# A change to a kernel

A Trainium2 kernel in raw Bass. Each change is traced through the code before it is run; then its result is given, and at the end why.

## The inputs

From the reference program:

~~~python
kernel_name = 'mk_lm_tower_d2_tok_ids768_r4_b6f0ea'
~~~

The reference program's inputs, by name, type and shape:

~~~text
x: int32 [32, 128]
L0_tok_wte: float32 [50257, 192]
L0_tok_W_proj: float32 [512, 192]
L0_tok_ln_w: float32 [192]
L0_tok_ln_b: float32 [192]
L0_tok_W_val: float32 [512, 192]
L0_tok_W_out: float32 [192, 512]
L0_tok_trace0: float32 [8, 64, 64]
L0_attn_W_qkv: float32 [192, 576]
L0_attn_b_qkv: float32 [576]
L0_ffn_Ws: float32 [192, 8]
L0_ffn_bs: float32 [8]
L0_ffn_W1: float32 [8, 192, 768]
L0_ffn_b1: float32 [8, 768]
L0_ffn_W2: float32 [8, 768, 192]
L0_ffn_b2: float32 [8, 192]
L1_attn_Wqk: float32 [16, 192, 192]
L1_attn_Wvk: float32 [16, 12, 192]
L1_ffn_w1: float32 [192, 768]
L1_ffn_b1: float32 [768]
L1_ffn_w2: float32 [768, 192]
L1_ffn_b2: float32 [192]
L1_ffn_router_w: float32 [192, 3]
L1_ffn_router_b: float32 [3]
L1_ffn_w_down: float32 [3, 192, 8]
L1_ffn_w_up: float32 [3, 8, 192]
~~~

## The kernel

This version passes the check below. Parts that the changes do not touch are left out, as marked.

~~~python
from contextlib import ExitStack
import numpy as np
import concourse.bass as bass
from concourse import mybir
P = 128
SEQS, S, D = 32, 128, 192
TOK = SEQS * S
DA, DB = 128, D - 128
DB1 = DB + 1
HEADS0, PH = 8, 64
EXPERTS, F0 = 8, 768
FC = F0 // P
TILES = TOK // P + EXPERTS - 1
HEADS, HO = 16, D // 16
PAIRS = HEADS // 2
LOW, RANK = 3, 8
RD = LOW * RANK + LOW
GS = 4
GROUPS = SEQS // GS
GT = GS * S
# ... lines 21 to 27 stand in the diff
ACT = mybir.ActivationFunctionType
X = mybir.AxisListType.X
def wait(eng, sem, count):
    if isinstance(count, int) and count <= 0:
        return
    assert isinstance(count, int) or count.min_val > 0
    eng.wait_ge(sem, count)
def qa_col(q):
    return slice(q, q + 1) if isinstance(q, int) else bass.ds(q, 1)
def live(step, lag, n, first=0):
# ... lines 38 to 47 left out
class Region:
    def __init__(self, tensor, size):
        self.tensor, self.size, self.at = tensor, size, 0
    def again(self, at=0):
        r = Region(self.tensor, self.size)
        r.at = at
        return r
    def take(self, *shape):
        n = int(np.prod(shape))
        assert self.at + n <= self.size, (self.at, n, self.size)
        v = self.tensor[:, self.at:self.at + n]
        self.at += n
        if len(shape) == 1:
            return v
        names = "abcd"[:len(shape)]
        return v.rearrange(f"p ({' '.join(names)}) -> p {' '.join(names)}", **dict(zip(names, shape)))
    def view(self, *shape):
        return self.again().take(*shape)
class Shared:
    pass
# ... lines 68 to 80 stand in the diff
        k.rd = keep.take(SEQS, RD)
        k.up = keep.take(D)
        k.b1 = keep.take(FC)
        k.ident = keep.take(P)
        k.pmax = keep.take(SEQS)
        k.slot = keep.take(SEQS).bitcast(U32)
        k.tile_expert = keep.take(TILES).bitcast(I32)
# ... lines 88 to 97 stand in the diff
        k.paced = k.sem("paced")
        k.started = k.sem("started")
# ... lines 100 to 110 stand in the diff
    tok, tok2 = k.rows.view(SEQS, D), k.H
    w = k.work.again()
    nrm = w.take(4, D + 1)
    st, mv, ve, rs = w.take(4, 6), w.take(4, 2), w.take(4, 1), w.take(4, 1)
    t_ = k.turned.again()
    nta, ntb = t_.take(SEQS, S + 1), t_.take(SEQS, S + 1)
    zeros = k.wide.again().take(D)
    sem = k.sem
# ... lines 119 to 124 left out
    with nc.Block() as block:
        @block.sync
        def _(sp):
            sp.dma_start(k.ids, A["ids"]).then_inc(ids_in, 16)
            sp.dma_start(k.ident, A["ident"]).then_inc(ident_in, 16)
            sp.wait_ge(zeros_set, 1)
            sp.dma_start(k.sorted_x.rearrange("(t p) d -> p t d", p=P),
                         zeros.unsqueeze(1).to_broadcast([P, TILES, D])).then_inc(k.zero_filled, 16)
            for g in range(GROUPS):
                sp.wait_ge(landed, GS * (g + 1))
                sp.dma_start(tok2[0:S - 2, GS * g:GS * (g + 1), :], tok[2:S, GS * g:GS * (g + 1), :]
                             ).then_inc(shift_dma[g % 2], 16)
                sp.wait_ge(shift_dma[g % 2], 16 * (g // 2 + 1))
                sp.sem_inc(shifted, GS)
            sp.wait_ge(k.zero_filled, 16)
        @block.gpsimd
        def _(pool):
# ... lines 142 to 149 left out
            for s in range(SEQS + 1):
                if s + 3 < SEQS:
                    gather(s + 3)
                if s < SEQS:
                    pool.wait_ge(tok_dma[s % 4], 16 * (s // 4 + 1))
                    pool.sem_inc(landed, 1)
                if s >= 1:
# ... lines 157 to 159 left out
                    pool.tensor_tensor(ve[:, r, :], mv[:, r, 1:2], k.eps, ALU.add).then_inc(eps_in, 1)
# ... lines 161 to 189 left out
        def _(pe):
            pe.wait_ge(ident_in, 16)
            pe.wait_ge(preset, 6)
            for t, j, _ in steps(pe, SEQS, 1, 4):
                if live(t, 1, SEQS):
                    r, b = (j - 1) % 4, k.bank[(j - 1) % 2]
                    first, last = isinstance(t, int) and t == 1, isinstance(t, int) and t == SEQS
# ... lines 197 to 206 left out
        def _(act):
            act.wait_ge(preset, 6)
            for t, j, _ in steps(act, SEQS, 0, 4):
                act.wait_ge(turned_in, t + 1)
                act.copy(nta[:, t, 1:S + 1], k.bank[j % 2][:, 0:S]).then_inc(turned_out, 1)
                act.copy(ntb[0:DB1, t, 1:S + 1], k.bank[j % 2][0:DB1, S:2 * S]).then_inc(turned_out, 1)
def fold_trace(nc, k, A):
# ... lines 214 to 224 left out
    bank, sem = k.bank, k.sem
# ... lines 226 to 228 left out
    with nc.Block() as block:
        @block.sync
        def _(sp):
            for dst, src in (
                (wq[:, 0, :], A["wq_t"][0:DA, :]), (wq[0:DB, 1, :], A["wq_t"][DA:D, :]),
                (wk[:, 0, :], A["wk_t"][0:DA, :]), (wk[0:DB, 1, :], A["wk_t"][DA:D, :]),
                (la, A["ln"][0:DA, :]), (lb[0:DB1, :], A["ln"][DA:D + 1, :]),
                (lta, A["ln_t"][0:DA, :]), (ltb[0:DB, :], A["ln_t"][DA:D, :]),
                (wvt[:, 0, :], A["w_val_t"][0:DA, :]), (wvt[0:DB, 1, :], A["w_val_t"][DA:D, :]),
                (wpt[:, 0, :], A["w_proj_t"][0:DA, :]), (wpt[0:DB, 1, :], A["w_proj_t"][DA:D, :]),
                (wp[0:PH, :, :], A["w_proj_h"]), (wo[0:PH, :, :], A["w_out_h"]),
                (t0[0:PH, :], A["trace0_h"]),
            ):
                sp.dma_start(dst, src).then_inc(weights_in, 16)
        ALL = 16 * 15
        @block.tensor
        def _(pe):
            def two(out, lhs, rhs, chunk_b, signal=None):
                pe.matmul(out, lhs[0], rhs[0], start=True, stop=False)
                mm = pe.matmul(out, lhs[1], rhs[1], start=False, stop=True)
# ... lines 249 to 269 left out
            for h in range(HEADS0):
                b = (3, 4, 5, 6)[h // 2]
                mm = pe.matmul(bank[b][0:PH, D * (h % 2):D * (h % 2 + 1)], trace[0:PH, PH * h:PH * (h + 1)],
# ... lines 273 to 276 left out
            for c, (lo, hi) in enumerate(((0, DA), (DA, D))):
                for h in range(HEADS0):
                    mm = pe.matmul(bank[c][0:hi - lo, 0:D], xt[0:PH, h, lo:hi], wo[0:PH, h, :],
# ... lines 280 to 286 left out
        def _(act):
            act.wait_ge(weights_in, ALL)
            act.mul(t0s[0:PH, :], t0[0:PH, :], DECAY).then_inc(decayed, 1)
            for c, n in enumerate((DA, DB1)):
                act.wait_ge(gram_done, c + 1)
                act.mul(k.gram[0:n, c, :], bank[c][0:n, 0:D + 1], float(D) ** -0.5).then_inc(gram_out, 1)
        @block.vector
        def _(dve):
# ... lines 295 to 304 left out
            dve.scalar_tensor_tensor(trace[0:PH, :], bank[2][0:PH, :], UPD, t0s[0:PH, :],
                                     ALU.mult, ALU.add).then_inc(copied, 1)
# ... lines 307 to 317 left out
def attend_linear(nc, k, A):
    t_ = k.turned.again()
    nta, ntb = t_.take(SEQS, S + 1), t_.take(SEQS, S + 1)
    H, e2, bank, sem = k.H, k.rows.view(SEQS, D), k.bank, k.sem
# ... lines 322 to 325 left out
    ea, et = w.take(2, D), w.take(4, 2, S)
# ... lines 327 to 330 left out
    st, mv, ve, rs = (w.take(2, 4, n) for n in (6, 2, 1, 1))
    small_in, ones_set = sem("b_small_in"), sem("b_ones")
# ... lines 333 to 335 left out
    s_in, s_out, o_in, added = sem("s_in"), sem("s_out"), sem("o_in"), sem("b_added")
    t2_in, t2_out, l_in, l_out, stored = sem("t2_in"), sem("t2_out"), sem("l_in"), sem("l_out"), sem("e2_stored")
    with nc.Block() as block:
        @block.sync
        def _(sp):
# ... lines 341 to 344 left out
            ):
                sp.dma_start(dst, src).then_inc(small_in, 16)
            wd = k.wide.again()
            k.w1a, k.w1b = wd.take(EXPERTS, F0), wd.take(EXPERTS, F0)
            k.w2e = wd.take(EXPERTS, FC, D)
            for q in range(0, EXPERTS, 2):
                sp.dma_start(k.w1a[:, q:q + 2, :], A["w1_e"][0:DA, q:q + 2, :]).then_inc(k.experts_in, 16)
# ... lines 352 to 365 stand in the diff
            for t, j, _ in steps(pool, SEQS, 9, 4):
                if live(t, 0, SEQS):
                    wait(pool, mixed, t - 3)
                    pool.tensor_copy(na[:, j, :], nta[:, t, 0:S]).then_inc(moved, 1)
                    pool.tensor_copy(nb[0:DB1, j, :], ntb[0:DB1, t, 0:S]).then_inc(moved, 1)
                for i, lag in ((0, 3), (1, 9)):
                    if live(t, lag, SEQS):
# ... lines 373 to 381 left out
        def _(pe):
            pe.wait_ge(small_in, 16 * 6)
            for t, j, _ in steps(pe, SEQS, 9, 4):
# ... lines 385 to 390 left out
                if live(t, 3, SEQS):
# ... lines 392 to 395 left out
                    pe.transpose(bank[1][0:DB, S:2 * S], ea[:, r, DA:D], k.ident).then_inc(t1_in, 1)
# ... lines 397 to 515 left out
def route(nc, k):
    lg, oh_w = k.logits, k.turned.again()
    before = k.consts[:, 0:P]
# ... lines 519 to 522 left out
    low, ex, eq, hot, one = (w.take(SEQS, EXPERTS) for _ in range(5))
# ... lines 524 to 529 left out
    e2, bank, sem = k.rows.view(SEQS, D), k.bank, k.sem
# ... lines 531 to 534 left out
    with nc.Block() as block:
        @block.vector
        def _(dve):
# ... lines 538 to 571 left out
            dve.tensor_copy(k.slot, slot_f).then_inc(slots_ready, 1)
# ... lines 573 to 577 left out
        def _(act):
            act.wait_ge(did, 4)
            act.activation(ex, low, ACT.Exp).then_inc(exp_done, 1)
        @block.tensor
        def _(pe):
            pe.wait_ge(did, 8)
            flat = one.rearrange("p s e -> p (s e)")
            pe.matmul(bank[0][:, 0:SEQS * EXPERTS], before, flat, start=True, stop=True).then_inc(ranked, 1)
            pe.matmul(bank[1][:, 0:SEQS * EXPERTS], square, flat, start=True, stop=True).then_inc(ranked, 1)
        @block.gpsimd
        def _(pool):
            pool.wait_ge(k.zero_filled, 16)
            pool.wait_ge(slots_ready, 1)
            for s in range(SEQS):
                pool.indirect_dma_start(k.sorted_x, bass.IndirectOffsetOnAxis(k.slot[:, s:s + 1], 0),
                                        e2[:, s, :], None).then_inc(scattered, 16)
            pool.wait_ge(scattered, 16 * SEQS)
def experts(nc, k, A):
    t_ = k.turned.again()
# ... lines 597 to 607 stand in the diff
    bound = dict(min_val=0, max_val=EXPERTS - 1)
    with nc.Block() as block:
        @block.sync
        def _(sp):
            sp.dma_start(b2, A["b2_e"].partition_broadcast(P)).then_inc(b2_in, 16)
            for t, j, b in steps(sp, TILES, 1, 3):
                if live(t, 0, TILES):
# ... lines 615 to 623 stand in the diff
                if live(t, 1, TILES):
                    s, r = t - 1, (j - 1) % 3
                    e = pe.value_load(k.tile_expert[0:1, bass.ds(s, 1)], **bound)
                    pe.wait_ge(t_out, 2 * s + 2)
                    wait(pe, gelued, 2 * s)
                    for q in range(2):
                        o, c = bank[q][:, 0:HALF], slice(HALF * q, HALF * (q + 1))
# ... lines 631 to 633 left out
                if live(t, 2, TILES):
                    s, r = t - 2, (j - 2) % 3
                    for q in range(2):
                        pe.wait_ge(gelued, 2 * s + 1 + q)
                        wait(pe, v_out, 2 * s - 1 + q)
                        for c in range(3):
                            mm = pe.transpose(bank[2 + q][:, P * c:P * (c + 1)],
                                              hg[:, r, HALF * q + P * c:HALF * q + P * (c + 1)], k.ident)
                        mm.then_inc(v_in, 1)
                if live(t, 3, TILES):
# ... lines 644 to 647 left out
                    for c in range(FC):
                        mm = pe.matmul(bank[4][:, 0:D], ht[:, r, c, :], k.w2e[:, e, c, :],
                                       start=(c == 0), stop=(c == FC - 1))
                    mm.then_inc(w_in, 1)
                if live(t, 0, TILES):
# ... lines 653 to 655 left out
                    pe.transpose(bank[5][0:DB, P:2 * P], xr[:, j, DA:D], k.ident).then_inc(t_in, 1)
        @block.scalar
        def _(act):
            act.wait_ge(ones_set, 3)
            for t, j, b in steps(act, TILES, 3, 3):
# ... lines 661 to 667 left out
                if live(t, 0, TILES):
                    act.wait_ge(t_in, t + 1)
                    wait(act, u_in, 2 * t - 4)
                    act.copy(xt[:, j, 0, :], bank[5][:, 0:P]).then_inc(t_out, 1)
                    act.copy(xt[0:DB, j, 1, :], bank[5][0:DB, P:2 * P]).then_inc(t_out, 1)
                if live(t, 3, TILES):
                    s = t - 3
                    act.wait_ge(y_ready, s + 1)
                    act.dma_start(k.sorted_y[bass.ds(s * P, P), :], yr[:, j, :]).then_inc(y_dma[j], 16)
            for j in range(3):
                act.wait_ge(y_dma[j], 16 * (TILES // 3))
        @block.vector
        def _(dve):
            for r in range(3):
                dve.memset(xt[DB:DB1, r, 1, :], 1.0).then_inc(ones_set, 1)
            dve.wait_ge(b2_in, 16)
            for t, j, b in steps(dve, TILES, 3, 3):
# ... lines 685 to 692 left out
                if live(t, 3, TILES):
                    s = t - 3
                    e = dve.value_load(k.tile_expert[0:1, bass.ds(s, 1)], **bound)
                    dve.wait_ge(w_in, s + 1)
                    wait(dve, y_dma[j], 16 * (b - 1))
# ... lines 698 to 891 stand in the diff
            dve.memset(vz[:, 1, :], 0.0).then_inc(vz_set, 1)
            for r in range(2):
# ... lines 894 to 991 stand in the diff
    g3 = w.take(SEQS, LOW * RANK)
    low, ex, pr, keep, kp, comb = (w.take(SEQS, LOW) for _ in range(6))
    mx, sm, inv, c1, c2, den, dinv = (w.take(SEQS) for _ in range(7))
    AR = LOW * RANK + 1
# ... lines 996 to 1003 left out
    with nc.Block() as block:
# ... lines 1005 to 1053 left out
        def _(act):
            act.wait_ge(did, 2)
            act.activation(ex, low, ACT.Exp).then_inc(exped, 1)
            act.activation(g3, k.rd[:, :, 0:LOW * RANK], ACT.Gelu).then_inc(gelued3, 1)
            for g in groups(act):
                for f in range(FC):
                    act.wait_ge(u_in, FC * g + f + 1)
                    wait(act, o_in, GS * g)
                    act.activation(ht[:, f, :], bank[f % 3][:, :], ACT.Gelu, bias=k.b1[:, f:f + 1]
                                   ).then_inc(gelued, 1)
        @block.tensor
        def _(pe):
            for g in groups(pe):
                e4 = k.e4_all[:, bass.ds(g * GS, GS), :, :]
                for f in range(FC):
# ... lines 1069 to 1073 left out
                    if f == 4:
                        pe.wait_ge(al_in, g + 1)
                        wait(pe, al_out, g)
                        for j in range(GS):
                            mm = pe.transpose(bank[3][0:AR, S * j:S * (j + 1)], al4[:, j, :], k.ident)
                        mm.then_inc(al_t, 1)
                pe.wait_ge(al_out, g + 1)
                for j in range(GS):
# ... lines 1082 to 1085 left out
                    for f in range(FC):
                        pe.wait_ge(gelued, FC * g + f + 1)
                        mm = pe.matmul(o, ht[:, f, c], k.w2[:, f, :], start=False, stop=(f == FC - 1))
                    mm.then_inc(o_in, 1)
        @block.sync
        def _(sp):
            for g in groups(sp):
                for j in range(GS):
                    sp.wait_ge(summed, GS * g + j + 1)
                    sp.dma_start(out[bass.ds((GS * g + j) * S, S), :], ob[:, j, :]).then_inc(stored[j], 16)
            for j in range(GS):
                sp.wait_ge(stored[j], 16 * GROUPS)
def kernel(**inputs):
# ... lines 1099 to 1104 left out
    rd = np.zeros((D + 1, RD), np.float32)
# ... lines 1106 to 1108 left out
    wz = np.zeros((D, PAIRS, 3 * P), np.float32)
# ... lines 1110 to 1114 left out
    lag = place[None, :] - place[:, None]
# ... lines 1116 to 1119 left out
    arrays = {
# ... lines 1121 to 1128 left out
        "ln_t": np.concatenate([np.diag(ln_w), ln_b[:, None]], axis=1),
        "w_val_t": x["L0_tok_W_val"].T, "w_proj_t": x["L0_tok_W_proj"].T,
        "w_proj_h": x["L0_tok_W_proj"].reshape(HEADS0, PH, D).transpose(1, 0, 2),
        "w_out_h": x["L0_tok_W_out"].T.reshape(HEADS0, PH, D).transpose(1, 0, 2),
        "trace0_h": x["L0_tok_trace0"].transpose(1, 0, 2).reshape(PH, HEADS0 * PH),
        "ws_aug": np.concatenate([x["L0_ffn_Ws"], x["L0_ffn_bs"][None]]),
# ... lines 1135 to 1141 stand in the diff
        "up_aug": np.concatenate([x["L1_ffn_w_up"].reshape(LOW * RANK, D), x["L1_ffn_b2"][None]]),
    }
    nc = bacc.Bacc("TRN2", target_bir_lowering=False, num_devices=1)
    sent, args = {}, {}
    for name, a in arrays.items():
        a = np.ascontiguousarray(a)
# ... lines 1148 to 1153 left out
~~~

## The check

Each version is built for the chip and then run in the instruction-level simulator with its race detector on. The run must end, and the outputs must be finite and agree with the reference within bounds. A version can fail by a data race, a semaphore race, a deadlock, NaN or inf, wrong values, a read of memory that it has not written, or a refusal by the build. The simulator fills memory that was never written with NaN and refuses most reads of bytes that still belong to an earlier tile.

## Change 1, to the kernel above

~~~diff
--- before.py
+++ after.py
@@ -21,7 +21,11 @@
 EPS = 1e-5
 DECAY, LR = 0.99, 0.1
 ALPHA = 0.99
+HG, HP = 2, PAIRS // 2
+HT = HG * S
+WZ = PAIRS * 3 * P + D
 F32 = mybir.dt.float32
+F32R = mybir.dt.float32r
 I32 = mybir.dt.int32
 U32 = mybir.dt.uint32
 ALU = mybir.AluOpType
@@ -68,13 +72,13 @@
 def tower(nc, A, out):
     with ExitStack() as ctx:
         k = Shared()
+        k.ctx = ctx
         k.sem = lambda name: ctx.enter_context(nc.semaphore(name))
         def region(name, size):
             return Region(ctx.enter_context(nc.sbuf_tensor(name, [P, size], F32)), size)
         k.bank = [ctx.enter_context(nc.psum_tensor(f"bank{i}", [P, 512], F32)) for i in range(8)]
-        keep = region("keep", 10700)
+        keep = region("keep", 10316)
         k.H = keep.take(SEQS, D)
-        k.wvk = keep.take(2, D)
         k.w1 = keep.take(2, F0)
         k.w2 = keep.take(FC, D)
         k.rdw = keep.take(2, RD)
@@ -88,10 +92,7 @@
         k.ids = keep.take(SEQS).bitcast(I32)
         k.half_neg = keep.take(1)
         k.eps = keep.take(1)
-        k.wide = region("wide", 2 * EXPERTS * F0 + EXPERTS * FC * D)
-        k.rows = region("rows", SEQS * D)
         k.turned = region("turned", 2 * SEQS * (S + 1))
-        k.work = region("work", 6350)
         k.sorted_x = nc.dram_tensor("sorted_x", (TILES * P, D), F32, kind="Internal").ap()
         k.sorted_y = nc.dram_tensor("sorted_y", (TILES * P, D), F32, kind="Internal").ap()
         k.zero_filled = k.sem("zero_filled")
@@ -100,11 +101,23 @@
         k.late_in = k.sem("late_in")
         k.experts_in = k.sem("experts_in")
         k.wz_in = k.sem("wz_in")
-        embed(nc, k, A)
-        fold_trace(nc, k, A)
-        attend_linear(nc, k, A)
-        route(nc, k)
-        experts(nc, k, A)
+        with ExitStack() as left:
+            k.wide = Region(left.enter_context(nc.sbuf_tensor(
+                "wide", [P, 2 * EXPERTS * F0 + EXPERTS * FC * D], F32)), 2 * EXPERTS * F0 + EXPERTS * FC * D)
+            with ExitStack() as right:
+                k.rows = Region(right.enter_context(nc.sbuf_tensor("rows", [P, SEQS * D], F32, side="right")),
+                                SEQS * D)
+                k.work = Region(right.enter_context(nc.sbuf_tensor("work", [P, 6350], F32, side="right")), 6350)
+                embed(nc, k, A)
+                fold_trace(nc, k, A)
+                attend_linear(nc, k, A)
+                route(nc, k)
+            k.wz = ctx.enter_context(nc.sbuf_tensor("wz_high_and_b", [P, 2, WZ], F32R, side="right"))
+            k.raw_a = ctx.enter_context(nc.sbuf_tensor("wz_a", [P, WZ], F32, side="right"))
+            with nc.sbuf_tensor("wz_b", [P, WZ], F32, side="right") as k.raw_b:
+                pass
+            k.wz_low = ctx.enter_context(nc.sbuf_tensor("wz_low", [P, WZ], F32R, side="right"))
+            experts(nc, k, A)
         attend(nc, k, A)
         feed_forward(nc, k, out)
 def embed(nc, k, A):
@@ -352,14 +365,13 @@
                 sp.dma_start(k.w1b[0:DB1, q:q + 2, :], A["w1_e"][DA:D + 1, q:q + 2, :]).then_inc(k.experts_in, 16)
                 sp.dma_start(k.w2e[:, q:q + 2, :, :], A["w2_e"][:, q:q + 2, :, :]).then_inc(k.experts_in, 16)
             for dst, src in (
-                (k.wvk[:, 0, :], A["wvk_t"][0:DA, :]), (k.wvk[0:DB, 1, :], A["wvk_t"][DA:D, :]),
                 (k.w1[:, 0, :], A["w1_l"][0:DA, :]), (k.w1[0:DB, 1, :], A["w1_l"][DA:D, :]),
                 (k.w2, A["w2_l"]), (k.b1, A["b1_l"]), (k.up[0:LOW * RANK + 1, :], A["up_aug"]),
                 (k.rdw[:, 0, :], A["rd_aug"][0:DA, :]), (k.rdw[0:DB1, 1, :], A["rd_aug"][DA:D + 1, :]),
             ):
                 sp.dma_start(dst, src).then_inc(k.late_in, 16)
             sp.wait_ge(k.experts_in, 16 * 12)
-            sp.wait_ge(k.late_in, 16 * 9)
+            sp.wait_ge(k.late_in, 16 * 7)
         @block.gpsimd
         def _(pool):
             pool.wait_ge(ones_set, 6)
@@ -597,11 +609,10 @@
     xr, xt = t_.take(3, D), t_.take(3, 2, P)
     hg, ht, yr = t_.take(3, F0), t_.take(3, FC, P), t_.take(3, D)
     b2 = t_.take(EXPERTS, D)
-    k.wz = k.rows.view(2, PAIRS, 3 * P)
     bank, sem = k.bank, k.sem
     x_dma = [sem(f"x_dma{i}") for i in range(3)]
     y_dma = [sem(f"y_dma{i}") for i in range(3)]
-    b2_in, ones_set = sem("b2_in"), sem("c_ones")
+    b2_in, ones_set, split = sem("b2_in"), sem("c_ones"), sem("c_split")
     t_in, t_out, u_in, gelued = sem("c_t_in"), sem("c_t_out"), sem("c_u_in"), sem("c_gelued")
     v_in, v_out, w_in, y_ready = sem("c_v_in"), sem("c_v_out"), sem("c_w_in"), sem("c_y_ready")
     HALF = F0 // 2
@@ -615,9 +626,19 @@
                     wait(sp, t_in, t - 2)
                     sp.dma_start(xr[:, j, :], k.sorted_x[bass.ds(t * P, P), :]).then_inc(x_dma[j], 16)
                 if isinstance(t, int) and t == 2:
-                    sp.dma_start(k.wz[:, 0, :, :], A["wz"][0:DA]).then_inc(k.wz_in, 16)
-                    sp.dma_start(k.wz[0:DB, 1, :, :], A["wz"][DA:D]).then_inc(k.wz_in, 16)
-            sp.wait_ge(k.wz_in, 32)
+                    sp.dma_start(k.raw_a[:, :], A["wz"][0:DA]).then_inc(k.wz_in, 16)
+                    sp.dma_start(k.raw_b[0:DB, :], A["wz"][DA:D]).then_inc(k.wz_in, 16)
+                    sp.dma_start(k.raw_b[DB:P, :], A["wz"][DA:D]).then_inc(k.wz_in, 16)
+        @block.gpsimd
+        def _(pool):
+            pool.wait_ge(k.wz_in, 48)
+            pool.tensor_copy(k.wz[:, 0, :], k.raw_a[:, :]).then_inc(split, 1)
+            pool.tensor_copy(k.wz[:, 1, :], k.raw_b[:, :]).then_inc(split, 1)
+            pool.wait_ge(split, 2)
+            pool.tensor_tensor(k.wz[DB:P, 1, :], k.raw_b[DB:P, :], k.wz[DB:P, 1, :], ALU.subtract
+                               ).then_inc(split, 1)
+            pool.wait_ge(split, 3)
+            pool.tensor_tensor(k.wz_low[:, :], k.raw_a[:, :], k.wz[:, 0, :], ALU.subtract).then_inc(split, 1)
         @block.tensor
         def _(pe):
             for t, j, b in steps(pe, TILES, 3, 3):
@@ -698,194 +719,221 @@
                     dve.tensor_tensor(yr[:, j, :], bank[4][:, 0:D], b2[:, e, :], ALU.add).then_inc(y_ready, 1)
 def attend(nc, k, A):
     H, bank, sem = k.H, k.bank, k.sem
-    wz = k.wz
-    w = k.wide.again()
-    z = [(w.take(2 * GS, GT), w.take(GS, GT)) for _ in range(2)]
-    cur, ahead = w.take(2, GT), w.take(2, GT)
-    probs = w.take(2, 2 * GS, S)
+    wz, wz_low = k.wz, k.wz_low
+    VALUES = slice(PAIRS * 3 * P, WZ)
+    et = k.ctx.enter_context(nc.sbuf_tensor("tokens_turned", [P, 2, 4, HT], F32R))
+    AH, BH, AL, BL = range(4)
+    z = [k.ctx.enter_context(nc.sbuf_tensor(f"z{h}", [P, 3, 2, HP, HT], F32R)) for h in range(2)]
+    k.free = Region(k.ctx.enter_context(nc.sbuf_tensor("d_free", [P, 7200], F32)), 7200)
+    w = k.free
+    raw = Region(k.raw_a, WZ)
+    probs = raw.take(2, 2 * HP, S)
+    vk = raw.take(4, D)
     vz = w.take(2, 876)
-    vk, e3 = w.take(GS, D), w.take(2, 2 * P)
+    e3, e3s = w.take(2, 2 * P), w.take(2, 2, 2 * P)
     e4, e4t = w.take(2, D), w.take(2, 2, S)
-    neg, sums, rec = w.take(2, 2 * GS), w.take(2, 2 * GS), w.take(2, 2 * GS)
+    neg, sums, rec = w.take(2, 2 * HP), w.take(2, 2 * HP), w.take(2, 2 * HP)
     st, mv, ve, rs = (w.take(2, 4, n) for n in (6, 2, 1, 1))
     k.e4_all = k.turned.again().take(SEQS, 2, S)
     y = k.turned.again(2112).take(SEQS, D)
-    y_dma = [sem(f"yg_dma{i}") for i in range(GROUPS)]
+    YG = 4
+    y_dma = [sem(f"yg_dma{i}") for i in range(SEQS // YG)]
     vz_set, ones_set = sem("vz_set"), sem("d_ones")
     hy, ln3 = sem("d_hy"), [sem("d3_" + n) for n in ("stats", "aggr", "eps", "rstd", "normed")]
     ln4 = [sem("d4_" + n) for n in ("stats", "aggr", "eps", "rstd", "normed")]
-    t3_in, t3_out, cur_in, vk_in, vk_out = (sem("d_" + n) for n in ("t3_in", "t3_out", "cur_in", "vk_in", "vk_out"))
+    split, t3_in, t3_out, vk_in, vk_out = (sem("d_" + n) for n in ("split", "t3_in", "t3_out", "vk_in", "vk_out"))
     z_in = [sem(f"z_in{c}") for c in range(3)]
+    high_out = [sem(f"z_high_out{c}") for c in range(3)]
     z_out = [sem(f"z_out{c}") for c in range(3)]
     s_in = [sem(f"d_s_in{c}") for c in range(2)]
     maxed = [sem(f"d_maxed{c}") for c in range(2)]
     exped = [sem(f"d_exped{c}") for c in range(2)]
     recip, vz_out, pv_in, added = sem("d_recip"), sem("d_vz_out"), sem("d_pv_in"), sem("d_added")
     t4_in, t4_out, e4_kept, r_in, r_out = (sem("d_" + n) for n in ("t4_in", "t4_out", "e4_kept", "r_in", "r_out"))
-    C = 2 * GS
-    LEAD = 10
+    C = 8
+    LEAD = 6
     N = SEQS * 2
     def substeps(eng):
         for n in range(-LEAD, C):
             yield n // C, n % C
-        with eng.Fori(1, GROUPS - 2, 1) as g:
+        with eng.Fori(1, N // C - 1, 1) as g:
             for c in range(C):
                 yield g, c
-        for n in range(C * (GROUPS - 2), N + 5):
+        for n in range(N - C, N + 5):
             yield n // C, n % C
     def on(n, lo=0, hi=N):
         return not isinstance(n, int) or lo <= n < hi
+    def seq_at(g, at):
+        if at % 4 >= HG:
+            return None, None
+        i = HG * (at // 4) + at % 4
+        q = 4 * g + i
+        return (q, i % 4) if on(q, 0, SEQS) else (None, None)
+    def seqs_until(g, at):
+        n = 4 * g + HG * (at // 4) + min(at % 4, HG)
+        return min(max(n, 0), SEQS) if isinstance(n, int) else n
     def seq_ahead(g, c, lag):
-        c -= lag
-        if c >= C - 2:
-            return GS * (g + 2) + c - (C - 2), (c - (C - 2)) % 4
-        if -2 <= c < 0:
-            return GS * (g + 1) + c + 2, c + 2
-        if 0 <= c < 2:
-            return GS * (g + 1) + c + 2, c + 2
-        return None, None
+        return seq_at(g, c - lag + 6)
     def seq_behind(g, c, lag):
-        c -= lag
-        if c >= GS:
-            return GS * g + c - GS, c - GS
-        if -GS <= c < 0:
-            return GS * (g - 1) + c + GS, c + GS
-        return None, None
-    def seqs_on(q):
-        return q is not None and on(q, 0, SEQS)
+        return seq_at(g, c - lag - 2)
     with nc.Block() as block:
         @block.gpsimd
         def _(pool):
             def gather(q):
                 pool.indirect_dma_start(y[:, q, :], None, k.sorted_y,
                                         bass.IndirectOffsetOnAxis(k.slot[:, q:q + 1], 0)
-                                        ).then_inc(y_dma[q // GS], 16)
+                                        ).then_inc(y_dma[q // YG], 16)
             pool.sem_inc(e4_kept, 2)
-            for q in range(GS):
+            for q in range(YG):
                 gather(q)
-            asked = GS
+            asked = YG
             for g, c in substeps(pool):
                 n = C * g + c
                 for q, r, (stats, aggr, eps_in, rstd, normed), i in (
                         (*seq_ahead(g, c, 0), ln3, 0), (*seq_behind(g, c, 1), ln4, 1)):
-                    if seqs_on(q):
+                    if q is not None:
                         pool.wait_ge(aggr, q + 1)
                         pool.tensor_tensor(ve[:, i, r, :], mv[:, i, r, 1:2], k.eps, ALU.add
                                            ).then_inc(eps_in, 1)
                         pool.wait_ge(eps_in, q + 1)
                         pool.tensor_tensor(rs[:, i, r, :], ve[:, i, r, :], k.half_neg, ALU.pow
                                            ).then_inc(rstd, 1)
+                q, r = seq_ahead(g, c, 1)
+                if q is not None:
+                    pool.wait_ge(ln3[4], q + 1)
+                    wait(pool, t3_in, q - 1)
+                    pool.sem_inc(k.paced)
+                    pool.tensor_copy(e3s[:, r % 2, 0, :].bitcast(F32R), e3[:, r % 2, :]).then_inc(split, 1)
+                    pool.wait_ge(split, 2 * q + 1)
+                    pool.tensor_tensor(e3s[:, r % 2, 1, :], e3[:, r % 2, :], e3s[:, r % 2, 0, :], ALU.subtract
+                                       ).then_inc(split, 1)
                 while isinstance(n, int) and asked < SEQS and asked < 2 * (n + LEAD) + 6:
                     gather(asked)
                     asked += 1
                 q, r = seq_behind(g, c, 3)
-                if seqs_on(q):
+                if q is not None:
                     pool.wait_ge(t4_out, 2 * q + 2)
-                    if isinstance(n, int):
-                        wait(pool, ln3[0], min(SEQS, q + 9))
                     pool.tensor_copy(k.e4_all[:, q, 0, :], e4t[:, r % 2, 0, :]).then_inc(e4_kept, 1)
                     pool.tensor_copy(k.e4_all[0:DB, q, 1, :], e4t[0:DB, r % 2, 1, :]).then_inc(e4_kept, 1)
         @block.tensor
         def _(pe):
             pe.wait_ge(vz_set, 2)
             for g, c in substeps(pe):
-                n, half, j = C * g + c, c // GS, c % GS
-                par = c % 2
+                n, half, j = C * g + c, (c // HG) % 2, c % HG
+                par, slot = c % 2, c // 4
                 cols = slice(S * j, S * (j + 1))
                 if on(n):
                     for i in range(3):
-                        pe.wait_ge(z_out[i], n - j + GS)
-                    pe.wait_ge(cur_in, GS * g + j + 1)
-                    za, zc = z[half]
+                        pe.wait_ge(z_out[i], n - j + HG)
+                    e, zz = et[:, slot], z[half]
                     for odd in range(2):
-                        o = bank[odd][:, :].rearrange("p (a b) -> p a b", a=GS)
+                        o = bank[odd][:, :].rearrange("p (a b) -> p a b", a=HP)
                         rows = slice(DB * odd, DB * (odd + 1))
+                        high, low, b = (zz[:, i, odd, :, cols] for i in range(3))
                         wait(pe, exped[odd], n)
-                        pe.matmul(o, cur[:, 0, cols], za[:, odd::2, cols], start=True, stop=False)
-                        pe.matmul(o, cur[rows, 1, cols], zc[rows, :, cols], start=False, stop=True
+                        pe.matmul(o, e[:, AH, cols], high, start=True, stop=False)
+                        pe.matmul(o, e[:, AL, cols], high, start=False, stop=False)
+                        pe.matmul(o, e[:, AH, cols], low, start=False, stop=False)
+                        pe.matmul(o, e[:, BH, cols], b, start=False, stop=False)
+                        pe.matmul(o, e[rows, BL, cols], zz[rows, 2, odd, :, cols], start=False, stop=True
                                   ).then_inc(s_in[odd], 1)
+                if on(n, -HG, N - HG):
+                    src = et[:, (slot + half) % 2]
+                    wait(pe, t3_out, 4 * g + HG * (slot + half + 1))
+                    for i in (2, 0, 1):
+                        wait(pe, z_out[i], n + HG)
+                        for pp in range(2):
+                            m = 3 * P * (HP * (1 - half) + 2 * j + pp) + P * i
+                            m = slice(m, m + P)
+                            o = bank[2 + i][:, HT * pp:HT * (pp + 1)]
+                            pe.matmul(o, wz[:, 0, m], src[:, AH, :], start=True, stop=False)
+                            pe.matmul(o, wz[:, 0, m], src[:, AL, :], start=False, stop=False)
+                            pe.matmul(o, wz_low[:, m], src[:, AH, :], start=False, stop=False)
+                            pe.matmul(o, wz[:, 1, m], src[:, BH, :], start=False, stop=False)
+                            mm = pe.matmul(o, wz[0:DB, 1, m], src[0:DB, BL, :], start=False, stop=True)
+                        mm.then_inc(z_in[i], 1)
+                q, r = seq_ahead(g, c, 2)
+                if q is not None:
+                    pe.wait_ge(split, 2 * q + 2)
+                    wait(pe, t3_out, q)
+                    for i in range(4):
+                        mm = pe.transpose(bank[6][:, S * i:S * (i + 1)],
+                                          e3s[:, r % 2, i // 2, P * (i % 2):P * (i % 2) + P], k.ident)
+                    mm.then_inc(t3_in, 1)
+                q, r = seq_behind(g, c, 3)
+                if q is not None:
+                    pe.wait_ge(ln4[4], q + 1)
+                    wait(pe, t4_out, 2 * q)
+                    pe.transpose(bank[7][:, 0:S], e4[:, r % 2, 0:DA], k.ident)
+                    pe.transpose(bank[7][0:DB, S:2 * S], e4[:, r % 2, DA:D], k.ident).then_inc(t4_in, 1)
+                if on(n - 1):
+                    wait(pe, added, n - 1)
+                else:
+                    wait(pe, added, min(n, N))
+                wait(pe, vk_out, seqs_until(g, c + 2))
+                wait(pe, r_out, seqs_until(g, c - 6))
                 if on(n - 1):
                     pe.wait_ge(vz_out, 2 * n)
                     for odd in range(2):
                         pe.wait_ge(exped[odd], n)
-                    wait(pe, added, n - 1)
-                    for i in range(2 * GS):
+                    for i in range(2 * HP):
                         mm = pe.matmul(bank[5][:, 0:96], probs[:, 1 - par, i, :], vz[:, 1 - par, 96 * i:96 * i + 96],
-                                       start=(i == 0), stop=(i == 2 * GS - 1))
+                                       start=(i == 0), stop=(i == 2 * HP - 1))
                     mm.then_inc(pv_in, 1)
                 q, r = seq_behind(g, c, 4)
-                if seqs_on(q):
+                if q is not None:
                     pe.wait_ge(t4_out, 2 * q + 2)
-                    pe.matmul(bank[7][:, 256:256 + RD], e4t[:, r % 2, 0, :], k.rdw[:, 0, :],
+                    pe.matmul(bank[5][:, 288:288 + RD], e4t[:, r % 2, 0, :], k.rdw[:, 0, :],
                               start=True, stop=False)
-                    pe.matmul(bank[7][:, 256:256 + RD], e4t[0:DB1, r % 2, 1, :], k.rdw[0:DB1, 1, :],
+                    pe.matmul(bank[5][:, 288:288 + RD], e4t[0:DB1, r % 2, 1, :], k.rdw[0:DB1, 1, :],
                               start=False, stop=True).then_inc(r_in, 1)
-                q1 = GS * (g + 1) + j
-                if half == 0 and on(q1, 0, SEQS):
-                    pe.wait_ge(ln3[4], q1 + 1)
-                    wait(pe, t3_out, q1)
-                    wait(pe, vk_out, GS * g + GS)
-                    pe.transpose(bank[6][:, 0:S], e3[:, j % 2, 0:P], k.ident)
-                    pe.transpose(bank[6][:, S:2 * S], e3[:, j % 2, P:2 * P], k.ident).then_inc(t3_in, 1)
-                q, r = seq_behind(g, c, 3)
-                if seqs_on(q):
-                    pe.wait_ge(ln4[4], q + 1)
-                    wait(pe, r_out, q)
-                    pe.transpose(bank[7][:, 0:S], e4[:, r % 2, 0:DA], k.ident)
-                    pe.transpose(bank[7][0:DB, S:2 * S], e4[:, r % 2, DA:D], k.ident).then_inc(t4_in, 1)
-                if on(n, -GS, N - GS):
-                    src = ahead if half else cur
-                    if half:
-                        pe.wait_ge(t3_out, GS * (g + 2))
-                    else:
-                        pe.wait_ge(cur_in, GS * (g + 1))
-                    if isinstance(n, int) and n == -GS:
-                        pe.wait_ge(k.wz_in, 32)
-                    pair = GS * (1 - half) + j
-                    for i in range(3):
-                        wait(pe, z_out[i], n + GS)
-                        m = slice(P * i, P * (i + 1))
-                        pe.matmul(bank[2 + i][:, :], wz[:, 0, pair, m], src[:, 0, :], start=True, stop=False)
-                        pe.matmul(bank[2 + i][:, :], wz[0:DB, 1, pair, m], src[0:DB, 1, :],
-                                  start=False, stop=True).then_inc(z_in[i], 1)
-                if half == 1 and on(q1, 0, SEQS):
-                    pe.wait_ge(cur_in, q1 + 1)
-                    wait(pe, vk_out, q1)
-                    pe.matmul(bank[6][:, 256:256 + D], cur[:, 0, cols], k.wvk[:, 0, :], start=True, stop=False)
-                    pe.matmul(bank[6][:, 256:256 + D], cur[0:DB, 1, cols], k.wvk[0:DB, 1, :],
-                              start=False, stop=True).then_inc(vk_in, 1)
+                q, r = seq_ahead(g, c, 4)
+                if q is not None:
+                    e, cc = et[:, r // HG], slice(S * (r % HG), S * (r % HG + 1))
+                    o = bank[5][:, 96:96 + D]
+                    pe.matmul(o, e[:, AH, cc], wz[:, 0, VALUES], start=True, stop=False)
+                    pe.matmul(o, e[:, AL, cc], wz[:, 0, VALUES], start=False, stop=False)
+                    pe.matmul(o, e[:, AH, cc], wz_low[:, VALUES], start=False, stop=False)
+                    pe.matmul(o, e[:, BH, cc], wz[:, 1, VALUES], start=False, stop=False)
+                    pe.matmul(o, e[0:DB, BL, cc], wz[0:DB, 1, VALUES], start=False, stop=True).then_inc(vk_in, 1)
         @block.scalar
         def _(act):
             act.wait_ge(ones_set, 2)
             for g, c in substeps(act):
-                n, half, j = C * g + c, c // GS, c % GS
+                n, half, j = C * g + c, (c // HG) % 2, c % HG
                 par = c % 2
                 if on(n):
                     for odd in range(2):
                         act.wait_ge(maxed[odd], n + 1)
                         wait(act, pv_in, n - 1)
-                        for i in range(GS):
-                            a = GS * odd + i
+                        for i in range(HP):
+                            a = HP * odd + i
                             ins = act.activation(probs[:, par, a, :], bank[odd][:, S * i:S * (i + 1)], ACT.Exp,
                                                  bias=neg[:, par, a:a + 1], accum_out=sums[:, par, a:a + 1])
                         ins.then_inc(exped[odd], 1)
-                q1 = GS * (g + 1) + j
-                if half == 0 and on(q1, 0, SEQS):
-                    act.wait_ge(t3_in, q1 + 1)
-                    wait(act, z_in[2], C * g + GS)
-                    wait(act, cur_in, GS * (g + 1))
-                    act.copy(ahead[:, :, S * j:S * (j + 1)],
-                             bank[6][:, 0:2 * S].rearrange("p (a b) -> p a b", a=2)).then_inc(t3_out, 1)
+                if on(n, -HG, N - HG):
+                    zz, two = z[1 - half], slice(2 * j, 2 * j + 2)
+                    for i in (2, 0, 1):
+                        act.wait_ge(z_in[i], n + HG + 1)
+                        wait(act, s_in[1], n - j)
+                        b = bank[2 + i][:, :].rearrange("p (a b) -> p a b", a=2)
+                        if i < 2:
+                            act.copy(zz[:, 0, i, two, :], b).then_inc(high_out[i], 1)
+                        else:
+                            act.copy(zz[0:DB, 2, 0, two, :], b[0:DB]).then_inc(high_out[i], 1)
+                            act.copy(zz[DB:P, 2, 1, two, :], b[DB:P]).then_inc(high_out[i], 1)
+                q, r = seq_ahead(g, c, 2)
+                if q is not None:
+                    act.wait_ge(t3_in, q + 1)
+                    wait(act, s_in[1], n - j)
+                    act.copy(et[:, r // HG, :, S * j:S * (j + 1)],
+                             bank[6][:, :].rearrange("p (a b) -> p a b", a=4)).then_inc(t3_out, 1)
                 q, r = seq_behind(g, c, 3)
-                if seqs_on(q):
+                if q is not None:
                     act.wait_ge(t4_in, q + 1)
                     wait(act, e4_kept, 2 * q)
                     act.copy(e4t[:, r % 2, 0, :], bank[7][:, 0:S]).then_inc(t4_out, 1)
                     act.copy(e4t[0:DB, r % 2, 1, :], bank[7][0:DB, S:2 * S]).then_inc(t4_out, 1)
-                if on(n, -GS, N - GS):
-                    act.wait_ge(z_in[1], n + GS + 1)
-                    wait(act, s_in[1], n - j)
-                    act.copy(z[1 - half][0][:, 2 * j + 1, :], bank[3][:, :]).then_inc(z_out[1], 1)
         @block.vector
         def _(dve):
             dve.memset(vz[:, 0, :], 0.0).then_inc(vz_set, 1)
@@ -894,98 +942,99 @@
                 dve.memset(e4t[DB:DB1, r, 1, :], 1.0).then_inc(ones_set, 1)
             dve.wait_ge(vz_set, 2)
             for g, c in substeps(dve):
-                n, half, j = C * g + c, c // GS, c % GS
+                n, half, j = C * g + c, (c // HG) % 2, c % HG
                 par = c % 2
-                q1 = GS * (g + 1) + j
                 if on(n):
                     for odd in range(2):
                         dve.wait_ge(s_in[odd], n + 1)
-                        dve.tensor_reduce(neg[:, par, GS * odd:GS * (odd + 1)],
-                                          bank[odd][:, :].rearrange("p (a b) -> p a b", a=GS),
+                        dve.tensor_reduce(neg[:, par, HP * odd:HP * (odd + 1)],
+                                          bank[odd][:, :].rearrange("p (a b) -> p a b", a=HP),
                                           X, ALU.max, negate=True).then_inc(maxed[odd], 1)
                 q, r = seq_ahead(g, c, 1)
-                if seqs_on(q):
+                if q is not None:
                     dve.wait_ge(ln3[3], q + 1)
-                    wait(dve, t3_in, q - 1)
+                    wait(dve, split, 2 * q - 2)
                     dve.tensor_scalar(e3[:, r % 2, 0:D], H[:, q, :], mv[:, 0, r, 0:1], rs[:, 0, r, :],
                                       ALU.subtract, ALU.mult)
                     dve.tensor_scalar(e3[:, r % 2, D:2 * P], H[:, q, DA:D], mv[:, 0, r, 0:1], rs[:, 0, r, :],
                                       ALU.subtract, ALU.mult).then_inc(ln3[4], 1)
                 q, r = seq_behind(g, c, 2)
-                if seqs_on(q):
+                if q is not None:
                     dve.wait_ge(ln4[3], q + 1)
                     wait(dve, t4_in, q - 1)
                     dve.tensor_scalar(e4[:, r % 2, :], H[:, q, :], mv[:, 1, r, 0:1], rs[:, 1, r, :],
                                       ALU.subtract, ALU.mult).then_inc(ln4[4], 1)
-                if on(n - 1):
-                    dve.wait_ge(pv_in, n)
-                    last = GS * g + (c - 1) % GS if c else GS * g - 1
-                    hcols = slice(96 * (((c - 1) % C) // GS), 96 * (((c - 1) % C) // GS) + 96)
-                    dve.tensor_tensor(H[:, last, hcols], H[:, last, hcols], bank[5][:, 0:96], ALU.add
-                                      ).then_inc(added, 1)
-                q, r = seq_behind(g, c, 4)
-                if seqs_on(q):
-                    dve.wait_ge(r_in, q + 1)
-                    dve.tensor_copy(k.rd[:, q, :], bank[7][:, 256:256 + RD]).then_inc(r_out, 1)
                 qa, ra = seq_ahead(g, c, 0)
-                if seqs_on(qa):
+                if qa is not None:
                     if isinstance(qa, int):
-                        dve.wait_ge(y_dma[qa // GS], 16 * GS)
+                        dve.wait_ge(y_dma[qa // YG], 16 * YG)
                     dve.scalar_tensor_tensor(H[:, qa, :], y[:, qa, :], k.pmax[:, qa_col(qa)], H[:, qa, :],
                                              ALU.mult, ALU.add).then_inc(hy, 1)
-                if half == 1 and on(q1, 0, SEQS):
-                    dve.wait_ge(t3_out, q1 + 1)
-                    if on(n):
-                        dve.wait_ge(s_in[1], n + 1)
-                    wait(dve, z_in[2], C * g + C)
-                    dve.tensor_copy(cur[:, :, S * j:S * (j + 1)], ahead[:, :, S * j:S * (j + 1)]
-                                    ).then_inc(cur_in, 1)
-                if on(n, -GS, N - GS):
-                    dve.wait_ge(z_in[0], n + GS + 1)
-                    wait(dve, s_in[1], n - j)
-                    dve.tensor_copy(z[1 - half][0][:, 2 * j, :], bank[2][:, :]).then_inc(z_out[0], 1)
-                if seqs_on(qa):
-                    dve.wait_ge(hy, qa + 1)
-                    dve.sem_inc(k.paced)
-                    dve.bn_stats(st[:, 0, ra, :], H[:, qa, :]).then_inc(ln3[0], 1)
-                qb, rb = seq_behind(g, c, 1)
-                if seqs_on(qb):
-                    dve.wait_ge(added, n)
-                    dve.sem_inc(k.paced)
-                    dve.bn_stats(st[:, 1, rb, :], H[:, qb, :]).then_inc(ln4[0], 1)
                 if on(n):
                     for odd in range(2):
                         dve.wait_ge(exped[odd], n + 1)
                     dve.reciprocal(rec[:, par, :], sums[:, par, :]).then_inc(recip, 1)
+                if on(n, -HG, N - HG):
+                    zz, two = z[1 - half], slice(2 * j, 2 * j + 2)
+                    for i in (2, 0, 1):
+                        b = bank[2 + i][:, :].rearrange("p (a b) -> p a b", a=2)
+                        if i < 2:
+                            dve.wait_ge(high_out[i], n + HG + 1)
+                            dve.tensor_tensor(zz[:, 1, i, two, :], b, zz[:, 0, i, two, :], ALU.subtract
+                                              ).then_inc(z_out[i], 1)
+                        else:
+                            dve.wait_ge(high_out[i], 2 * (n + HG + 1))
+                            dve.tensor_tensor(zz[DB:P, 2, 0, two, :], b[0:DB], zz[0:DB, 2, 0, two, :],
+                                              ALU.subtract)
+                            dve.tensor_tensor(zz[0:DB, 2, 1, two, :], b[DB:P], zz[DB:P, 2, 1, two, :],
+                                              ALU.subtract).then_inc(z_out[i], 1)
+                if qa is not None:
+                    dve.wait_ge(hy, qa + 1)
+                    dve.sem_inc(k.paced)
+                    dve.bn_stats(st[:, 0, ra, :], H[:, qa, :]).then_inc(ln3[0], 1)
+                if on(n):
+                    q = 4 * g + HG * (c // 4) + j
+                    dve.wait_ge(recip, n + 1)
+                    wait(dve, vk_out, q + 1)
+                    wait(dve, pv_in, n - 1)
+                    for odd in range(2):
+                        at = (HP * odd) * 96 + HO * odd
+                        o = vz[:, par, at:at + 480].rearrange("p (a b) -> p a b", a=HP)[:, :, 0:HO]
+                        v = vk[:, HG * (c // 4) + j, 96 * half:96 * half + 96].rearrange("p (a b) -> p a b", a=HP)
+                        dve.tensor_tensor(o, v[:, :, HO * odd:HO * (odd + 1)],
+                                          rec[:, par, HP * odd:HP * (odd + 1)].unsqueeze(2).to_broadcast(
+                                              [P, HP, HO]), ALU.mult).then_inc(vz_out, 1)
+                wait(dve, pv_in, n if on(n - 1) else min(n, N))
+                wait(dve, vk_in, seqs_until(g, c + 3))
+                wait(dve, r_in, seqs_until(g, c - 5))
+                q, r = seq_ahead(g, c, 4)
+                if q is not None:
+                    dve.tensor_copy(vk[:, r, :], bank[5][:, 96:96 + D]).then_inc(vk_out, 1)
+                if on(n - 1):
+                    before = c - 1
+                    last = 4 * g + HG * (before // 4) + before % HG
+                    hcols = 96 * ((before // HG) % 2)
+                    dve.tensor_tensor(H[:, last, hcols:hcols + 96], H[:, last, hcols:hcols + 96],
+                                      bank[5][:, 0:96], ALU.add).then_inc(added, 1)
+                q, r = seq_behind(g, c, 4)
+                if q is not None:
+                    dve.tensor_copy(k.rd[:, q, :], bank[5][:, 288:288 + RD]).then_inc(r_out, 1)
+                qb, rb = seq_behind(g, c, 1)
+                if qb is not None:
+                    dve.wait_ge(added, n)
+                    dve.sem_inc(k.paced)
+                    dve.bn_stats(st[:, 1, rb, :], H[:, qb, :]).then_inc(ln4[0], 1)
                 for q, r, i, lns in ((qa, ra, 0, ln3), (qb, rb, 1, ln4)):
-                    if seqs_on(q):
+                    if q is not None:
                         dve.wait_ge(lns[0], q + 1)
                         dve.sem_inc(k.paced)
                         dve.bn_aggr(mv[:, i, r, :], st[:, i, r, :]).then_inc(lns[1], 1)
-                if on(n):
-                    dve.wait_ge(recip, n + 1)
-                    wait(dve, vk_out, GS * g + j + 1)
-                    wait(dve, pv_in, n - 1)
-                    for odd in range(2):
-                        at = (GS * odd) * 96 + HO * odd
-                        o = vz[:, par, at:at + 480].rearrange("p (a b) -> p a b", a=GS)[:, :, 0:HO]
-                        v = vk[:, j, 96 * half:96 * half + 96].rearrange("p (a b) -> p a b", a=GS)
-                        dve.tensor_tensor(o, v[:, :, HO * odd:HO * (odd + 1)],
-                                          rec[:, par, GS * odd:GS * (odd + 1)].unsqueeze(2).to_broadcast(
-                                              [P, GS, HO]), ALU.mult).then_inc(vz_out, 1)
-                if on(n, -GS, N - GS):
-                    dve.wait_ge(z_in[2], n + GS + 1)
-                    dve.tensor_copy(z[1 - half][1][:, j, :], bank[4][:, :]).then_inc(z_out[2], 1)
-                if half == 1 and on(q1, 0, SEQS):
-                    dve.wait_ge(vk_in, q1 + 1)
-                    wait(dve, vz_out, 2 * n + 2)
-                    dve.tensor_copy(vk[:, j, :], bank[6][:, 256:256 + D]).then_inc(vk_out, 1)
                 if isinstance(n, int) and n == C - 1:
-                    for i in range(GROUPS):
-                        dve.wait_ge(y_dma[i], 16 * GS)
+                    for i in range(SEQS // YG):
+                        dve.wait_ge(y_dma[i], 16 * YG)
 def feed_forward(nc, k, out):
     H, bank, sem = k.H, k.bank, k.sem
-    w = k.wide.again()
+    w = k.free.again()
     ht, ob = w.take(FC, GT), w.take(GS, D)
     al = w.take(SEQS, LOW * RANK + 1)
     al4, at = w.take(GS, LOW * RANK + 1), w.take(GT)
@@ -1135,7 +1184,7 @@
         "w1_e": np.concatenate([x["L0_ffn_W1"].transpose(1, 0, 2), x["L0_ffn_b1"][None]]),
         "w2_e": x["L0_ffn_W2"].reshape(EXPERTS, FC, P, D).transpose(2, 0, 1, 3),
         "b2_e": x["L0_ffn_b2"],
-        "wz": wz, "wvk_t": x["L1_attn_Wvk"].reshape(D, D).T,
+        "wz": np.concatenate([wz.reshape(D, PAIRS * 3 * P), x["L1_attn_Wvk"].reshape(D, D).T], axis=1),
         "w1_l": x["L1_ffn_w1"], "b1_l": x["L1_ffn_b1"].reshape(FC, P).T,
         "w2_l": x["L1_ffn_w2"].reshape(FC, P, D).transpose(1, 0, 2),
         "rd_aug": rd,
~~~

### Trace

**Step 1. Hunks, in order.**
- Constants: HG=2, HP=4, HT=256, WZ=8·384+192=3264; F32R added.
- `tower`: keep 10700→10316, `wvk` gone. `wide` is left-side and scoped; `rows` and `work` are right-side and scoped. Then `wz`, `raw_a`, a released `raw_b`, and `wz_low`.
- `attend_linear`: two `late_in` DMAs dropped, wait 9→7.
- `experts`: three loads on `wz_in`, a new Pool block on `c_split`.
- `attend`: F32R operands `et`, `z`, `wz`, `wz_low`; bank 5 shared by three products; bank 6 holds four transposes; LEAD 6; new waits.
- `feed_forward`: scratch comes from `k.free`. Host: `wz` concatenated with Wvk.

**Step 2. Space, in bytes.** First phase: keep 41264, turned 33024, wide 86016, rows 24576, work 25400, total 210280. Experts: 160304 left, plus 26112+13056+13056=52224 right, total 212528. Attend: 41264+33024=74288; `et` 8192, two `z` 49152, `d_free` 28800 give 160432; plus 52224 is 212656. The Trainium skill's SBUF page gives 224−16 KiB, about 208 KiB; with a few small builder constants taken off that is about 212,800, leaving about 150. That fits, narrowly. Keep drops 2·192=384, matching 10316.

**Step 3. Region takes.** `d_free` in attend: 1752+512+1024+384+512+48+80=4312 of 7200. `feed_forward`: 3072+768+800+100+512+768+576+224=6820. `raw`: 2048+768=2816 of 3264. All fit; lines 996 to 1003 are unseen.

**Step 4. Does `wz_low` destroy `raw_b`?** Both start at the same right-side bytes. Pool waits `wz_in` 48, which is all three DMAs in full. It copies both planes, waits `split` 2, subtracts on `raw_b[DB:P]`, and only after `pool.wait_ge(split, 3)` writes `wz_low`. The last `raw_b` read precedes that. Rows 64:128 of plane 1 become the low part of B, in place, equal partitions. `late_in`: 2+1+1+1+2=7 DMAs. Each phase is its own Block and waits for its own DMAs, so `rows` and `work` are finished before these writes.

**Step 5. Arithmetic of the split.** `e3` columns 192:256 repeat channels 128:192, so transposed BH rows 64:128 duplicate rows 0:64. BH against `wz[:,1]` gives high·high plus high·low; BL rows 0:64 add low·high. For z plane 2, odd 0 holds high in rows 0:64 and low in 64:128; odd 1 is reversed, and `e[rows, BL]` meets the high rows in both. Every row of plane 2 is written: two ACT copies and two DVE subtractions. Those subtractions take one PSUM input and start both inputs in the same partition. Both matmul operands are F32R everywhere; transposes use F32 with F32 `ident`. Only low·low is lost.

**Step 6. Substep indices.** `n=-6` is g=-1,c=2: lag 0 gives at=8, q=-4+4=0. n=-5 gives q=1, n=-2 gives q=2. The loop g=1..6 reaches at=13, q=24+7=31; the tail clips through `on`. At c=0,g=1, `seqs_until(g,-6)` is 4−4+2=2, positive. For c=0, `before=-1` gives last=4g−1 and half 1, correct.

**Step 7. z production.** At n=-2, slot=1 and half=1: wait `t3_out` −4+6=2, source `et[:,0]`, pairs 0 and 1 into z[0]; pairs 2 and 3 follow at n=−1. q0 and q1 were turned at n=-4 and −3. At n=2 the wait is 4; q2 and q3 were turned at n=0 and 1. Scores at n wait `z_out` n−j+2, exactly the two productions of that half. In a bank, the pp=1 start clears bits after pp=0 has finished, so data stay, as the PSUM page in the Trainium skill states. PE waits `z_out` n+2 before reusing banks 2..4; DVE reads them only after `high_out`, so ACT and DVE do not overlap there.

**Step 8. Overwrites of z and et.** ACT waits `s_in[1]` n−j before writing `z[1-half]`, covering that buffer's last scores. For q4 into `et` slot 0 at n=4 it waits 4, so scores through n=3 are done; production at n=1 and values at n=−2 and −1 are earlier on PE. No reader remains.

**Step 9. Could PE and DVE meet on bank 5?** At step n PE first waits `added` n−1, `vk_out` seqs_until(c+2), `r_out` seqs_until(c−6): every read of DVE steps up to n−1. DVE waits `pv_in` n, `vk_in` seqs_until(c+3), `r_in` seqs_until(c−5): every PE write of step n. At n=0 the added wait vanishes with nothing pending; at n=65 both use 64. The three groups run whole and in order on disjoint columns. Exclusive.

**Step 10. Removed wait on `ln3[0]`, q+9.** `e4_all[q]` fills 256q..256q+255 and y starts at 2112+192q'. For q=8 it hits y[0]; for q=31, up to y[31]. Pool writes e4_all for q=8 at n=21; y[0] was read at n=−6. For q=31 it is n=66, and y[31] was read at n=55. Pool itself waits `aggr` for the ahead sequence earlier, and `aggr` follows `hy`. That chain replaces the removed wait. Late gathers cannot land after: all are consumed first.

**Step 11. Small buffers.** `e3` reuse waits `split` 2q−2, which is q−2 fully consumed. `e3s` waits `t3_in` q−1. `e4t` is rewritten after `e4_kept` 2q, and the q−2 router matmul lies earlier on PE than q's transpose. `probs` waits `pv_in` n−1. vk slot q%4 is rewritten at n0+6 after its last use at n0+2.

**Step 12. Deadlock.** PE step n needs DVE step n−1 (`z_out`, `vz_out`, `added`), ACT step n−1 (`t3_out`), and Pool step n−1 (`split`). Pool step n−1 waits for DVE's `aggr` at the end of step n−1, which needs PE step n−1 only. DVE step n waits `high_out`, given by ACT step n from PE step n before PE's bank 5 waits. ACT's `e4_kept` 2q looks back two sequences. Gathers: four before the loop, q=4..7 by n=−5, all 32 by n=7, where DVE waits for all. No cycle appears.

**Step 13. Weighing.** No fault was found. The thinnest places are about 150 spare bytes and F32R legality, on which the Trainium skill says little. The riskiest new access is bank 5 under three producers, closed by DVE's waits on `pv_in`, `vk_in` and `r_in` with their PE counterparts on `added`, `vk_out` and `r_out`. The version is expected to pass.

Verdict before the run: it passes the check (chance of passing: 82 in 100).

### Result

The version passed the check.

## Why change 1 passed

A near version failed with a data race:

~~~text
PsumBankConflict: PSUM bank conflict (core 0): DVE READ(bank7) and the earlier Activation READ(bank7) both use PSUM bank 7, partitions 0-31, and nothing orders them: the earlier instruction is Activation instruction #557 and engine DVE is only synchronized with Activation instructions through #555.
Prior Instruction I-6997 : ACT TensorCopy out=[dt.float32@d_free_set+4056:[[7200, 64], [1, 128]]] in=[dt.float32@bank7_set+128:[[512, 64], [1, 128]]]  update:S[d_t4_out]++1
Current Instruction I-7733 : DVE TensorCopy wait:S[d_r_in]>=1 out=[dt.float32@keep_set+8886:[[10316, 128], [1, 27]]] in=[dt.float32@bank7_set+256:[[512, 128], [1, 27]]]  update:S[d_r_out]++1
~~~

From that version to this one:

~~~diff
--- before.py
+++ after.py
@@ -770,4 +770,7 @@
         q = 4 * g + i
         return (q, i % 4) if on(q, 0, SEQS) else (None, None)
+    def seqs_until(g, at):
+        n = 4 * g + HG * (at // 4) + min(at % 4, HG)
+        return min(max(n, 0), SEQS) if isinstance(n, int) else n
     def seq_ahead(g, c, lag):
         return seq_at(g, c - lag + 6)
@@ -850,21 +853,4 @@
                             mm = pe.matmul(o, wz[0:DB, 1, m], src[0:DB, BL, :], start=False, stop=True)
                         mm.then_inc(z_in[i], 1)
-                if on(n - 1):
-                    pe.wait_ge(vz_out, 2 * n)
-                    for odd in range(2):
-                        pe.wait_ge(exped[odd], n)
-                    wait(pe, added, n - 1)
-                    for i in range(2 * HP):
-                        mm = pe.matmul(bank[5][:, 0:96], probs[:, 1 - par, i, :], vz[:, 1 - par, 96 * i:96 * i + 96],
-                                       start=(i == 0), stop=(i == 2 * HP - 1))
-                    mm.then_inc(pv_in, 1)
-                q, r = seq_behind(g, c, 4)
-                if q is not None:
-                    pe.wait_ge(t4_out, 2 * q + 2)
-                    wait(pe, r_out, q)
-                    pe.matmul(bank[7][:, 256:256 + RD], e4t[:, r % 2, 0, :], k.rdw[:, 0, :],
-                              start=True, stop=False)
-                    pe.matmul(bank[7][:, 256:256 + RD], e4t[0:DB1, r % 2, 1, :], k.rdw[0:DB1, 1, :],
-                              start=False, stop=True).then_inc(r_in, 1)
                 q, r = seq_ahead(g, c, 2)
                 if q is not None:
@@ -881,9 +867,29 @@
                     pe.transpose(bank[7][:, 0:S], e4[:, r % 2, 0:DA], k.ident)
                     pe.transpose(bank[7][0:DB, S:2 * S], e4[:, r % 2, DA:D], k.ident).then_inc(t4_in, 1)
+                if on(n - 1):
+                    wait(pe, added, n - 1)
+                else:
+                    wait(pe, added, min(n, N))
+                wait(pe, vk_out, seqs_until(g, c + 2))
+                wait(pe, r_out, seqs_until(g, c - 6))
+                if on(n - 1):
+                    pe.wait_ge(vz_out, 2 * n)
+                    for odd in range(2):
+                        pe.wait_ge(exped[odd], n)
+                    for i in range(2 * HP):
+                        mm = pe.matmul(bank[5][:, 0:96], probs[:, 1 - par, i, :], vz[:, 1 - par, 96 * i:96 * i + 96],
+                                       start=(i == 0), stop=(i == 2 * HP - 1))
+                    mm.then_inc(pv_in, 1)
+                q, r = seq_behind(g, c, 4)
+                if q is not None:
+                    pe.wait_ge(t4_out, 2 * q + 2)
+                    pe.matmul(bank[5][:, 288:288 + RD], e4t[:, r % 2, 0, :], k.rdw[:, 0, :],
+                              start=True, stop=False)
+                    pe.matmul(bank[5][:, 288:288 + RD], e4t[0:DB1, r % 2, 1, :], k.rdw[0:DB1, 1, :],
+                              start=False, stop=True).then_inc(r_in, 1)
                 q, r = seq_ahead(g, c, 4)
                 if q is not None:
                     e, cc = et[:, r // HG], slice(S * (r % HG), S * (r % HG + 1))
                     o = bank[5][:, 96:96 + D]
-                    wait(pe, vk_out, q)
                     pe.matmul(o, e[:, AH, cc], wz[:, 0, VALUES], start=True, stop=False)
                     pe.matmul(o, e[:, AL, cc], wz[:, 0, VALUES], start=False, stop=False)
@@ -999,10 +1005,11 @@
                                           rec[:, par, HP * odd:HP * (odd + 1)].unsqueeze(2).to_broadcast(
                                               [P, HP, HO]), ALU.mult).then_inc(vz_out, 1)
+                wait(dve, pv_in, n if on(n - 1) else min(n, N))
+                wait(dve, vk_in, seqs_until(g, c + 3))
+                wait(dve, r_in, seqs_until(g, c - 5))
                 q, r = seq_ahead(g, c, 4)
                 if q is not None:
-                    dve.wait_ge(vk_in, q + 1)
                     dve.tensor_copy(vk[:, r, :], bank[5][:, 96:96 + D]).then_inc(vk_out, 1)
                 if on(n - 1):
-                    dve.wait_ge(pv_in, n)
                     before = c - 1
                     last = 4 * g + HG * (before // 4) + before % HG
@@ -1012,6 +1019,5 @@
                 q, r = seq_behind(g, c, 4)
                 if q is not None:
-                    dve.wait_ge(r_in, q + 1)
-                    dve.tensor_copy(k.rd[:, q, :], bank[7][:, 256:256 + RD]).then_inc(r_out, 1)
+                    dve.tensor_copy(k.rd[:, q, :], bank[5][:, 288:288 + RD]).then_inc(r_out, 1)
                 qb, rb = seq_behind(g, c, 1)
                 if qb is not None:
~~~

The easiest place to break is PSUM bank 5, which now carries the probability-value, value and router products. PE writes there only after `wait(pe, added, ...)`, `wait(pe, vk_out, seqs_until(g, c + 2))` and `wait(pe, r_out, seqs_until(g, c - 6))`. DVE reads only after `pv_in`, `vk_in` and `r_in` cover the PE writes of its own step. The two engines therefore alternate.

In the near version the router product was in `bank[7][:, 256:256 + RD]`, beside the transposes that ACT copies. The message fits q=0 against q=1. DVE waits `d_r_in` >= 1, which is q=0. ACT writes `d_free` +4056, which is `e4t` slot 1, plane 1 (3672+256+128), so q=1. `r_in` covers only q=0's copies; PE then transposes q=1, and nothing orders ACT's read of it with DVE's read.

The columns are disjoint, but the rule is per bank and quadrant. It comes from the message and from the Trainium skill's PSUM page, which counts reads against reads. Here `dve.tensor_copy(k.rd[:, q, :], bank[5][:, 288:288 + RD])` takes DVE off bank 7, leaving PE and ACT there, ordered by `t4_in` and `t4_out`. The near version on a chip: not run; the page gives a collision error and wrong reads.

The trace in hindsight. Step 9 decided it: its counts for `added`, `vk_out`, `r_out` and their DVE counterparts recount correctly, n=0 and n=65 included. The trace never checks bank 7, where the near version failed.
Step 5, "Both matmul operands are F32R everywhere": false. `probs` with `vz`, and `e4t` with `k.rdw`, are F32 pairs; only the z, score and value products use F32R.
Step 12, "which needs PE step n−1 only": false. Before that `aggr`, DVE also waits for ACT's `exped` and `high_out` of the same step. No cycle results.
The byte totals recount, with about 150 spare. The run settles the doubts on space and on F32R acceptance by the build. Step 3 noted unseen lines without resting on them.

To carry over. When products are moved between PSUM banks, list every engine that touches each bank and check that waits order each pair by bank and quadrant, reads against reads and disjoint columns included. Where several products share a bank, recount each wait at the first, looped and last steps.
